# A change to a kernel

A Trainium2 kernel in Tile for eight cores. Each change is traced through the code before it is run; then its result is given, and at the end why.

## The kernel

This version passes the check below.

~~~python
import concourse.bass as bass
import concourse.tile as tile
from concourse import mybir
from concourse.libnrt import PhysicalAddress, get_dma_mask_from_physical, logical_to_physical_core_id
BF = mybir.dt.bfloat16
F32 = mybir.dt.float32
ACTF = mybir.ActivationFunctionType
OP = mybir.AluOpType
AX = mybir.AxisListType
ET = mybir.EngineType
RG = [list(range(8))]
ALL8 = ("core_a", "core_b", "hbm")
T = 858
D = 192
H = 384
NE = 64
EL = 8
FH = 768
TP = 896
TA = 512
ROWS = (128, 128, 128, 128, 128, 128, 90)
def input_shard_spec():
    return {
        "x": (ALL8, None, None, None),
        "txt": (ALL8, None, None),
        "L0_ffn_w1": (ALL8, None, None),
        "L0_ffn_b1": (ALL8, None),
        "L0_ffn_w2": (ALL8, None, None),
        "L0_ffn_b2": (ALL8, None),
    }
def to_pa(arm, rank):
    logical = arm.logical - arm.logical % 8 + rank
    return PhysicalAddress.from_phys(logical_to_physical_core_id(logical, arm.node_id_4), node_id=arm.node_id_4)
def kernel(tc, ins, outs):
    nc = tc.nc
    with (
        tc.sbuf_pool(name="c", bufs=1) as cp,
        tc.sbuf_pool(name="w", bufs=3) as wp,
        tc.psum_pool(name="ps", bufs=1) as pp,
        nc.allow_low_precision(reason="bf16 activations"),
        tc.manual_schedule(engines={ET.PE, ET.DVE, ET.Activation, ET.Pool, ET.SP}),
    ):
        body(tc, nc, ins, outs[0], cp, wp, pp)
def tok(ap, j):
    if j < 4:
        return ap[:, j:TA:4]
    if j < 6:
        return ap[:, TA + j - 4 : 768 : 2]
    return ap[:, 768:T]
def body(tc, nc, ins, out, cp, wp, pp):
    V, S, G, PE = nc.vector, nc.scalar, nc.gpsimd, nc.tensor
    PSB = {"t": 3, "s": 3, "x": 2}
    ones = cp.tile([128, 128], BF, name="ones")
    V.memset(ones[:], 1.0)
    def ps(tag, dt=F32, fill=0):
        t = pp.tile([128, 512], F32, name="ps_" + tag, tag=tag, bufs=PSB[tag])
        for _ in range(fill):
            PE.matmul(t[:, 0:128], lhsT=ones[:], rhs=ones[:], start=True, stop=True)
        return t[:].bitcast(BF) if dt == BF else t[:]
    def row(ap):
        return ap.rearrange("(o d) -> o d", o=1)
    x_sb = cp.tile([84, 8, 224], BF, name="x_sb")
    tw = cp.tile([96, 2, 768], BF, name="tw")
    P = cp.tile([128, 7, D], BF, name="P")
    clsr = cp.tile([1, 2, D], BF, name="clsr")
    tokb = cp.tile([128, D], BF, name="tokb")
    cwb = cp.tile([128, H, 4], BF, name="cwb")
    cols = cp.tile([128, 3, 3], BF, name="cols")
    cw4 = cp.tile([128, 3, 4], BF, name="cw4")
    W1a = cp.tile([128, H], BF, name="W1a")
    W1b = cp.tile([128, H], BF, name="W1b")
    W2a = cp.tile([128, H], BF, name="W2a")
    W2b = cp.tile([64, H], BF, name="W2b")
    WfX = cp.tile([128, 3, 256], BF, name="WfX")
    bfb = cp.tile([128, D], BF, name="bfb")
    bfc = cp.tile([128, 2], BF, name="bfc")
    phA = cp.tile([128, NE], BF, name="phA")
    phB = cp.tile([64, NE], BF, name="phB")
    scl = cp.tile([128, 1], BF, name="scl")
    w1e = cp.tile([97, EL, 2, FH], BF, name="w1e")
    w2e = cp.tile([128, EL, 6 * D], BF, name="w2e")
    b2r = cp.tile([1, EL, D], BF, name="b2r")
    pos = ins["L0_tok_pos_embedding"]
    txt = ins["txt"]
    col = lambda n: ins[n].rearrange("(k p) -> p k", p=128)
    phi = ins["L0_ffn_phi"].rearrange("d n o -> d (n o)")
    W1, W2, bf = ins["L0_attn_W1"], ins["L0_attn_W2"], ins["L0_attn_bf"]
    nc.sync.dma_start(out=x_sb[:], in_=ins["x"][0].rearrange("c (y i) w -> (c y) i w", i=8))
    nc.scalar.dma_start(out=tw[:], in_=ins["L0_tok_w"].rearrange("(k p) f -> p k f", p=96))
    zer = cp.tile([1, 128], BF, name="zer")
    V.memset(zer[:], 0.0)
    tiny = cp.tile([1, 8], F32, name="tiny")
    V.memset(tiny[:], 1.0)
    S.sqrt(tiny[:, 6:7], tiny[:, 7:8])
    ident = cp.tile([128, 128], BF, name="ident")
    G.memset(ident[:], 0.0)
    G.affine_select(
        out=ident[:], in_=ident[:], compare_op=OP.not_equal, fill=1.0, base=0,
        pattern=[[-1, 128]], channel_multiplier=1,
    )
    V.memset(P[:, 4:7, :], 0.0)
    nc.sync.dma_start(out=P[:, 0:4, :], in_=pos[0, 0:512, :].rearrange("(p a) d -> p a d", a=4))
    nc.sync.dma_start(out=phA[:], in_=phi[0:128])
    nc.sync.dma_start(out=cwb[:], in_=ins["L0_attn_conv_w"].rearrange("(u c) o k -> u (c o) k", u=1).broadcast_to([128, H, 4]))
    nc.sync.dma_start(out=P[0:96, 4:6, :], in_=pos[0, 512:704, :].rearrange("(p a) d -> p a d", a=2))
    nc.sync.dma_start(out=P[96:109, 4:6, :], in_=pos[0, 704:730, :].rearrange("(p a) d -> p a d", a=2))
    nc.sync.dma_start(out=W1a[:], in_=W1[0:128])
    nc.sync.dma_start(out=W1b[0:64], in_=W1[128:192])
    nc.sync.dma_start(out=W1b[64:128], in_=W1[128:192])
    nc.sync.dma_start(out=W2a[:], in_=W2[0:128])
    nc.sync.dma_start(out=W2b[:], in_=W2[128:192])
    for i, n in enumerate(("L0_attn_conv_b", "L0_attn_b1", "L0_attn_b2")):
        nc.sync.dma_start(out=cols[:, i, :], in_=col(n))
    nc.sync.dma_start(out=cw4[:], in_=ins["L0_attn_conv_w"].rearrange("(m p) o k -> p m (o k)", p=128))
    nc.sync.dma_start(out=WfX[:, :, 0:D], in_=ins["L0_attn_Wf"].rearrange("(k p) f -> p k f", p=128))
    nc.sync.dma_start(out=bfb[:], in_=row(bf).broadcast_to([128, D]))
    nc.gpsimd.dma_start(out=tokb[:], in_=row(ins["L0_tok_b"]).broadcast_to([128, D]))
    nc.gpsimd.dma_start(out=phB[:], in_=phi[128:192])
    nc.gpsimd.dma_start(out=clsr[:, 0, :], in_=ins["L0_tok_cls_token"][0])
    nc.gpsimd.dma_start(out=clsr[:, 1, :], in_=pos[0, 0:1, :])
    nc.gpsimd.dma_start(out=P[0:90, 6, :], in_=txt[0, 38:128, :])
    nc.gpsimd.dma_start(out=P[109:112, 4:6, :], in_=txt[0, 0:6, :].rearrange("(p a) d -> p a d", a=2))
    nc.gpsimd.dma_start(out=P[112:128, 4:6, :], in_=txt[0, 6:38, :].rearrange("(p a) d -> p a d", a=2))
    nc.gpsimd.dma_start(out=scl[:], in_=row(ins["L0_ffn_scale"]).broadcast_to([128, 1]))
    nc.sync.dma_start(out=bfc[:, 0:1], in_=bf[0:128].rearrange("(p o) -> p o", o=1))
    nc.sync.dma_start(out=bfc[0:64, 1:2], in_=bf[128:192].rearrange("(p o) -> p o", o=1))
    for q in range(2):
        es = slice(q * 4, q * 4 + 4)
        nc.sync.dma_start(
            out=w1e[0:96, es].rearrange("p e k f -> p (e k) f"),
            in_=ins["L0_ffn_w1"][es].rearrange("e (k p) f -> p (e k) f", p=96),
        )
        nc.sync.dma_start(
            out=w2e[:, es], in_=ins["L0_ffn_w2"][es].rearrange("e (p c) d -> p e (c d)", p=128)
        )
        if q == 0:
            nc.sync.dma_start(out=w1e[96:97, :, 1, :], in_=ins["L0_ffn_b1"].rearrange("(o e) f -> o e f", o=1))
            nc.sync.dma_start(out=b2r[:], in_=ins["L0_ffn_b2"].rearrange("(o e) d -> o e d", o=1))
    mhalf = cp.tile([128, 7], F32, name="mhalf")
    V.memset(mhalf[:], -0.5)
    xA = cp.tile([128, 3 + T], BF, name="xA")
    xB = cp.tile([128, 3 + T], BF, name="xB")
    V.memset(xA[:, 0:3], 0.0)
    V.memset(xB[:, 0:3], 0.0)
    agT = cp.tile([128, 3, TP], BF, name="agT")
    V.memset(agT[:, :, T:], 0.0)
    xr = cp.tile([97, 2, 32, EL], BF, name="xr")
    V.memset(xr[:], 0.0)
    V.memset(xr[96:97, 1, 0:8, :], 1.0)
    h1b = cp.tile([128, 7, 256], BF, name="h1b")
    V.memset(h1b[:, 6, D:], 0.0)
    PT = cp.tile([128, 3, 1 + 28 * 27], BF, name="PT")
    V.memset(PT[:, :, 0:1], 0.0)
    xb = cp.tile([84, 28, 64], BF, name="xb")
    for q in range(2):
        (V.tensor_copy, S.copy)[q](
            out=xb[:, q * 14 : q * 14 + 14, :].bitcast(F32).rearrange("p b (i j) -> p b i j", i=8),
            in_=x_sb[:].bitcast(F32)[:, :, q * 56 : q * 56 + 56].rearrange("p i (b j) -> p b i j", j=4),
        )
    twb = cp.tile([96, 2, 6, 128], BF, name="twb")
    for k in range(2):
        (V.tensor_copy, S.copy)[k](
            out=twb[:, k].bitcast(F32).rearrange("p q (x i j) -> p q i x j", x=2, i=8),
            in_=tw[:, k].bitcast(F32).rearrange("p (q i x j) -> p q i x j", q=6, i=8, x=2),
        )
    sqA = cp.tile([128, NE], BF, name="sqA")
    sqB = cp.tile([64, NE], BF, name="sqB")
    G.tensor_tensor(out=sqA[:], in0=phA[:], in1=phA[:], op=OP.mult)
    G.tensor_tensor(out=sqB[:], in0=phB[:], in1=phB[:], op=OP.mult)
    crow = cp.tile([1, D], F32, name="crow")
    G.tensor_tensor(out=crow[:], in0=clsr[:, 0, :], in1=clsr[:, 1, :], op=OP.add)
    W1cA = cp.tile([128, 4, H], BF, name="W1cA")
    W1cB = cp.tile([128, 2, H], BF, name="W1cB")
    cwT = cp.tile([128, 4, H], BF, name="cwT")
    bc = lambda w, n: w.unsqueeze(1).broadcast_to([w.shape[0], n, H])
    G.tensor_tensor(
        out=W1cB[0:64], in0=cwb[0:64].rearrange("p c k -> p k c")[:, 0:4:2, :], in1=bc(W1b[0:64], 2), op=OP.mult
    )
    PTv = PT[:, :, 1:].rearrange("p c (y b) -> p c y b", y=28)
    twT = cp.tile([128, 6, D], BF, name="twT")
    def tw_tr(h, eng):
        pt = ps("t", BF)
        for q in range(3):
            for k in range(2):
                PE.transpose(
                    pt[:, q * D + k * 96 : q * D + k * 96 + 96], twb[:, k, h * 3 + q, :], ident[0:96, 0:96]
                )
        eng(out=twT[:, h * 3 : h * 3 + 3, :], in_=pt[:, 0 : 3 * D].rearrange("p (q d) -> p q d", q=3))
    for g, (lo, hi, tag, eng) in enumerate(
        ((0, 9, "s", V.tensor_copy), (9, 18, "s", S.copy), (18, 23, "s", V.tensor_copy), (23, 27, "x", S.copy))
    ):
        pt = ps(tag, BF, fill=26 if g == 0 else 0)
        for bx in range(lo, hi):
            q = bx - lo
            PE.transpose(
                pt[:, q * 84 : q * 84 + 84], xb[:, bx : bx + 2, :].rearrange("p b f -> p (b f)"), ident[0:84, 0:84]
            )
        if g == 1:
            tw_tr(0, S.copy)
        eng(
            out=PTv[:, :, :, lo:hi],
            in_=pt[:, 0 : (hi - lo) * 84].rearrange("p (b c y) -> p c y b", b=hi - lo, c=3),
        )
    tw_tr(1, V.tensor_copy)
    for a, b, k in ((0, 4, 128), (4, 6, 109)):
        V.tensor_tensor(
            out=P[0:k, a:b, :], in0=P[0:k, a:b, :], in1=tokb[0:k].unsqueeze(1).broadcast_to([k, b - a, D]), op=OP.add
        )
    h1 = cp.tile([128, 7, D], BF, name="h1")
    st = cp.tile([128, 7, 6], F32, name="st")
    mv = cp.tile([128, 7, 2], F32, name="mv")
    rs = cp.tile([128, 7], F32, name="rs")
    sd = cp.tile([128, 7], F32, name="sd")
    xn = cp.tile([128, 7, D], BF, name="xn")
    hp = {}
    def s1_mm(j, fill=0):
        pt = ps("t", fill=fill)[:, 0:D]
        PE_pos = lambda start: PE.matmul(pt, lhsT=ident[:], rhs=P[:, j, :], start=start, stop=True)
        if j == 6:
            PE_pos(True)
        else:
            m = 128 if j < 4 else 109
            base, step = (j, 4) if j < 4 else (TA + j - 4, 2)
            if m < 128:
                PE.matmul(pt, lhsT=ident[:], rhs=P[:, j, :], start=True, stop=False)
            for c in range(3):
                for dy in range(2):
                    s0 = base + dy * 27
                    PE.matmul(
                        pt[0:m], lhsT=PT[:, c, s0 : s0 + step * (m - 1) + 1 : step], rhs=twT[:, c * 2 + dy, :],
                        start=(m == 128 and c == 0 and dy == 0), stop=(m < 128 and c == 2 and dy == 1),
                    )
            if m == 128:
                PE_pos(False)
        hp[j] = pt
    def s1_st(j):
        if j == 0:
            V.tensor_copy(out=hp[0][0:1], in_=crow[:])
        V.bn_stats(st[:, j, :], hp[j])
        S.copy(out=h1[:, j, :], in_=hp[j])
        V.bn_aggr(mv[:, j, :], st[:, j, :])
    def s1_rs(lo, hi):
        V.tensor_scalar(out=rs[:, lo:hi], in0=mv[:, lo:hi, 1], scalar1=1e-5, scalar2=None, op0=OP.add)
        G.tensor_tensor(out=rs[:, lo:hi], in0=rs[:, lo:hi], in1=mhalf[:, lo:hi], op=OP.pow)
    def s1_hb(b):
        n = 2 if b < 3 else 1
        sl = slice(2 * b, 2 * b + n)
        G.tensor_tensor(
            out=h1b[:, sl, 0:D], in0=h1[:, sl, :], in1=bfb[:].unsqueeze(1).broadcast_to([128, n, D]), op=OP.add
        )
    def s1_norm(j):
        V.tensor_scalar(
            out=xn[:, j, :], in0=h1[:, j, :], scalar1=mv[:, j, 0:1],
            scalar2=rs[:, j : j + 1], op0=OP.subtract, op1=OP.mult,
        )
    def s1_tr(lo, hi, fill=0):
        pa, pb = ps("x", BF, fill), ps("s", BF)
        for j in range(lo, hi):
            c = slice((j - lo) * 128, (j - lo + 1) * 128)
            PE.transpose(pa[:, c], xn[:, j, 0:128], ident[:])
        for j in range(lo, hi):
            c = slice((j - lo) * 128, (j - lo + 1) * 128)
            PE.transpose(pb[0:64, c], xn[:, j, 128:192], ident[:])
        for l, h in ((lo, hi),) if lo == 0 else ((4, 6), (6, 7)):
            t0, n = ((0, 512), None, (512, 256), (768, 90))[l // 2]
            a = h - l
            s0 = (l - lo) * 128
            f = lambda ap: ap[:, s0 : s0 + n].rearrange("p (a q) -> p a q", a=a)
            w = lambda ap, c: ap[:, c + t0 : c + t0 + n].rearrange("p (q a) -> p a q", a=a)
            V.tensor_copy(out=w(xA, 3), in_=f(pa))
            S.copy(out=w(xB[0:64], 3), in_=f(pb[0:64]))
            S.copy(out=w(xB[64:128], 2), in_=f(pb[0:64]))
    cbt = cp.tile([128, 3], F32, name="cbt")
    b2c = cp.tile([128, 3], F32, name="b2c")
    nb1 = cp.tile([128, 3], F32, name="nb1")
    cw3 = cp.tile([128, 3, 3], F32, name="cw3")
    cv = cp.tile([128, 3, 3], BF, name="cv")
    def conv_wA():
        V.tensor_tensor(out=W1cA[:], in0=cwT[:], in1=bc(W1a[:], 4), op=OP.mult)
    def conv_wB():
        V.tensor_tensor(out=W1cB[64:128], in0=cwT[64:128, 1:4:2, :], in1=bc(W1b[64:128], 2), op=OP.mult)
    def conv_bias():
        G.tensor_scalar(out=nb1[:], in0=cols[:, 1, :], scalar1=-1.0, scalar2=None, op0=OP.mult)
        G.tensor_copy(out=cw3[:, 2, :], in_=cw4[:, :, 0])
        G.tensor_tensor(out=cw3[:, 1, :], in0=cw3[:, 2, :], in1=cw4[:, :, 1], op=OP.add)
        G.tensor_tensor(out=cw3[:, 0, :], in0=cw3[:, 1, :], in1=cw4[:, :, 2], op=OP.add)
        G.tensor_tensor(
            out=cv[:].rearrange("p m t -> p t m"), in0=cw3[:], in1=nb1[:].unsqueeze(1).broadcast_to([128, 3, 3]),
            op=OP.mult,
        )
        G.tensor_tensor(out=cbt[:], in0=cw3[:, 0, :], in1=cw4[:, :, 3], op=OP.add)
        G.tensor_tensor(out=cbt[:], in0=cbt[:], in1=cols[:, 1, :], op=OP.mult)
        G.tensor_tensor(out=cbt[:], in0=cbt[:], in1=cols[:, 0, :], op=OP.add)
        G.tensor_copy(out=b2c[:], in_=cols[:, 2, :])
    def s2(m, c0, c1, fill=0):
        n = c1 - c0
        ms = slice(m * 128, m * 128 + 128)
        pg = ps("s", fill=fill)
        PE.matmul(pg[:, 0:n], lhsT=W2a[:, ms], rhs=xA[:, 3 + c0 : 3 + c1], start=True, stop=False)
        PE.matmul(pg[:, 0:n], lhsT=W2b[:, ms], rhs=xB[0:64, 3 + c0 : 3 + c1], start=False, stop=True)
        pa = ps("s")
        for tap in range(4):
            PE.matmul(
                pa[:, 0:n], lhsT=W1cA[:, tap, ms], rhs=xA[:, c0 + tap : c1 + tap], start=(tap == 0), stop=False
            )
        if c0 == 0:
            PE.matmul(pa[:, 0:3], lhsT=ident[:], rhs=cv[:, m, :], start=False, stop=False)
        for i in range(2):
            PE.matmul(
                pa[:, 0:n], lhsT=W1cB[:, i, ms], rhs=xB[:, c0 + 2 * i : c1 + 2 * i], start=False, stop=(i == 1)
            )
        g_sb = wp.tile([128, 512], BF, name="g_sb")
        a_sb = wp.tile([128, 512], BF, name="a_sb")
        S.activation(g_sb[:, 0:n], pg[:, 0:n], ACTF.Silu, bias=b2c[:, m : m + 1])
        S.activation(a_sb[:, 0:n], pa[:, 0:n], ACTF.Silu, bias=cbt[:, m : m + 1])
        V.tensor_tensor(out=agT[:, m, c0:c1], in0=a_sb[:, 0:n], in1=g_sb[:, 0:n], op=OP.mult)
    phcA = cp.tile([128, NE], BF, name="phcA")
    phcB = cp.tile([64, NE], BF, name="phcB")
    rn = cp.tile([128, NE], F32, name="rn")
    pm = cp.tile([128, NE], F32, name="pm")
    def phi_prep():
        pn = ps("x")
        for o, (a, b) in ((0, (sqA, sqB)), (NE, (phA, phB))):
            PE.matmul(pn[:, o : o + NE], lhsT=ones[:, 0:128], rhs=a[:], start=True, stop=False)
            PE.matmul(pn[:, o : o + NE], lhsT=ones[0:64, 0:128], rhs=b[:], start=False, stop=True)
        V.tensor_scalar(out=rn[:], in0=pn[:, 0:NE], scalar1=1e-24, scalar2=None, op0=OP.max)
        S.sqrt(rn[:], rn[:])
        S.copy(out=pm[:], in_=pn[:, NE : 2 * NE])
    def phi_prep2():
        for w, p, k in ((phcA, phA, 128), (phcB, phB, 64)):
            V.scalar_tensor_tensor(
                out=w[:], in0=pm[0:k], scalar=-1.0 / D, in1=p[:], op0=OP.mult, op1=OP.add
            )
        V.reciprocal(rn[:], rn[:])
        for w, k in ((phcA, 128), (phcB, 64)):
            V.scalar_tensor_tensor(
                out=w[:], in0=w[:], scalar=scl[0:k], in1=rn[0:k], op0=OP.mult, op1=OP.mult
            )
    WfTA = cp.tile([128, H], BF, name="WfTA")
    WfTB = cp.tile([64, H], BF, name="WfTB")
    bfp = cp.tile([128, NE], F32, name="bfp")
    def wf_tr():
        pa = ps("s", BF)
        pb = pa[:, 512:1024]
        for m in range(3):
            PE.transpose(pa[:, m * 128 : m * 128 + 128], WfX[:, m, 0:128], ident[:])
            PE.transpose(pb[0:64, m * 128 : m * 128 + 128], WfX[:, m, 128:192], ident[:])
        V.tensor_copy(out=WfTA[:], in_=pa[:, 0:H])
        S.copy(out=WfTB[:], in_=pb[0:64, 0:H])
    def wf_phi():
        pw = ps("x")
        for m in range(3):
            o = pw[:, m * NE : m * NE + NE]
            PE.matmul(o, lhsT=WfTA[:, m * 128 : m * 128 + 128], rhs=phcA[:], start=True, stop=False)
            PE.matmul(o, lhsT=WfTB[:, m * 128 : m * 128 + 128], rhs=phcB[:], start=False, stop=True)
        o = pw[:, 3 * NE : 4 * NE]
        PE.matmul(o, lhsT=bfc[:, 0:1].broadcast_to([128, 128]), rhs=phcA[:], start=True, stop=False)
        PE.matmul(o, lhsT=bfc[0:64, 1:2].broadcast_to([64, 128]), rhs=phcB[:], start=False, stop=True)
        V.tensor_copy(out=WfX[:, :, D:], in_=pw[:, 0 : 3 * NE].rearrange("p (m e) -> p m e", m=3))
        V.tensor_copy(out=bfp[:], in_=o)
    def u1(lo, hi):
        pu = ps("x")
        for j in range(lo, hi):
            o = pu[0 : ROWS[j], (j - lo) * NE : (j - lo + 1) * NE]
            PE.matmul(o, lhsT=tok(xA[:, 3:], j), rhs=phcA[:], start=True, stop=False)
            PE.matmul(o, lhsT=tok(xB[0:64, 3:], j), rhs=phcB[:], start=False, stop=True)
        for j in range(lo, hi):
            k = ROWS[j]
            V.scalar_tensor_tensor(
                out=h1b[0:k, j, D:], in0=pu[0:k, (j - lo) * NE : (j - lo + 1) * NE], scalar=sd[0:k, j : j + 1],
                in1=bfp[0:k], op0=OP.mult, op1=OP.add,
            )
    h2 = cp.tile([128, 7, D], BF, name="h2")
    st2 = cp.tile([128, 7, 6], F32, name="st2")
    mv2 = cp.tile([128, 7, 2], F32, name="mv2")
    s2t = cp.tile([128, 7], F32, name="s2t")
    q2 = cp.tile([128, 7], F32, name="q2")
    xn2 = cp.tile([128, 7, D], BF, name="xn2")
    L = cp.tile([128, 7, NE], BF, name="L")
    h2p = {}
    def s3_mm(j, ms):
        if ms[0] == 0:
            h2p[j] = ps("x" if j == 3 else "t")[:, 0:256]
        pt = h2p[j]
        if ms[0] == 0:
            PE.matmul(pt, lhsT=ident[:], rhs=h1b[:, j, :], start=True, stop=False)
        for m in ms:
            l = tok(agT[:, m], j) if j < 6 else agT[:, m, 768:TP]
            PE.matmul(pt, lhsT=l, rhs=WfX[:, m, :], start=False, stop=(m == 2))
    def s3_stat(lo, hi):
        js = slice(lo, hi)
        for j in range(lo, hi):
            V.bn_stats(st2[:, j, :], h2p[j][:, 0:D])
            S.copy(out=h2[:, j, :], in_=h2p[j][:, 0:D])
        for j in range(lo, hi):
            V.bn_aggr(mv2[:, j, :], st2[:, j, :])
        V.tensor_scalar(out=q2[:, js], in0=mv2[:, js, 1], scalar1=1e-5, scalar2=1e-24, op0=OP.add, op1=OP.mult)
        V.scalar_tensor_tensor(
            out=q2[:, js], in0=mv2[:, js, 1], scalar=float(D), in1=q2[:, js], op0=OP.mult, op1=OP.max
        )
        G.tensor_tensor(out=s2t[:, js], in0=q2[:, js], in1=mhalf[:, js], op=OP.pow)
    def s3_L(j):
        V.tensor_scalar(out=L[:, j, :], in0=h2p[j][:, D:], scalar1=s2t[:, j : j + 1], scalar2=None, op0=OP.mult)
    def s3_norm(j, eng=V):
        eng.tensor_scalar(
            out=xn2[:, j, :], in0=h2[:, j, :], scalar1=mv2[:, j, 0:1], scalar2=s2t[:, j : j + 1],
            op0=OP.subtract, op1=OP.mult,
        )
    mx = cp.tile([NE, 2], F32, name="mx")
    nmx = cp.tile([NE, 2], F32, name="nmx")
    sm = cp.tile([NE, 2], F32, name="sm")
    eT = cp.tile([NE, TP], BF, name="eT")
    dk = cp.tile([128, 7, NE], BF, name="dk")
    xsE = cp.tile([NE, 2, D], BF, name="xsE")
    GR = ((0, 4), (4, 7))
    LT = {}
    def lt(g, fill=0):
        lo, hi = GR[g]
        pt = LT[g] = ps("x", BF, fill)
        for j in range(lo, hi):
            k = ROWS[j]
            PE.transpose(pt[0:NE, (j - lo) * 128 : (j - lo) * 128 + k], L[0:k, j, :], ident[0:k, 0:k])
    def lt_n(g):
        return sum(ROWS[j] for j in range(*GR[g]))
    def lt_max(g):
        V.reduce_max(mx[:, g : g + 1], LT[g][0:NE, 0 : lt_n(g)], axis=AX.X)
        V.tensor_scalar(out=nmx[:, g : g + 1], in0=mx[:, g : g + 1], scalar1=-1.0, scalar2=None, op0=OP.mult)
    def lt_exp(g):
        lo, n = GR[g][0] * 128, lt_n(g)
        S.activation(
            eT[:, lo : lo + n], LT[g][0:NE, 0:n], ACTF.Exp, bias=nmx[:, g : g + 1], accum_out=sm[:, g : g + 1]
        )
    def disp1(g, cp1, fill=0):
        lo, hi = GR[g]
        pd = ps("s", BF, fill)
        for j in range(lo, hi):
            k = ROWS[j]
            PE.transpose(pd[0:k, j * NE : (j + 1) * NE], eT[:, j * 128 : j * 128 + k], ident[0:NE, 0:NE])
        if hi == 7:
            cp1(out=dk[:, lo:6, :], in_=pd[:, lo * NE : 6 * NE].rearrange("p (j n) -> p j n", n=NE))
            cp1(out=dk[0:90, 6, :], in_=pd[0:90, 6 * NE : 7 * NE])
        else:
            cp1(out=dk[:, lo:hi, :], in_=pd[:, lo * NE : hi * NE].rearrange("p (j n) -> p j n", n=NE))
    def disp2(g, cp2, fill=0):
        lo, hi = GR[g]
        px = ps("s", fill=fill)
        for j in range(lo, hi):
            k = ROWS[j]
            PE.matmul(
                px[0:NE, 0:D], lhsT=dk[0:k, j, :], rhs=xn2[0:k, j, :], start=(j == lo), stop=(j == hi - 1)
            )
        cp2(out=xsE[:, g, :], in_=px[0:NE, 0:D])
    cm = cp.tile([128, 7], F32, name="cm")
    ce = cp.tile([128, 7, NE], F32, name="ce")
    cs = cp.tile([128, 7], F32, name="cs")
    cn = cp.tile([128, 7, NE], BF, name="cn")
    cT = cp.tile([NE, TP], BF, name="cT")
    def b7(ap, g):
        lo, hi = GR[g]
        return ap[:, lo:hi].unsqueeze(2).broadcast_to([128, hi - lo, NE])
    def comb_max():
        V.reduce_max(cm[:], L[:], axis=AX.X)
        G.tensor_tensor(out=ce[:], in0=L[:], in1=cm[:].unsqueeze(2).broadcast_to([128, 7, NE]), op=OP.subtract)
    def comb_exp():
        S.activation(ce[:], ce[:], ACTF.Exp)
    def comb2(g, eng):
        js = slice(*GR[g])
        V.reduce_sum(cs[:, js], ce[:, js, :], axis=AX.X)
        V.reciprocal(cs[:, js], cs[:, js])
        eng.tensor_tensor(out=cn[:, js, :], in0=ce[:, js, :], in1=b7(cs, g), op=OP.mult)
    def comb_tr(g, eng):
        lo, hi = GR[g]
        pt = ps("s", BF)
        for j in range(lo, hi):
            PE.transpose(pt[0:NE, (j - lo) * 128 : (j - lo + 1) * 128], cn[:, j, :], ident[:])
        eng(out=cT[:, lo * 128 : hi * 128], in_=pt[0:NE, 0 : (hi - lo) * 128])
    phi_prep()
    s1_mm(0, fill=3)
    S.copy(out=cwT[:], in_=cwb[:].rearrange("p c k -> p k c"))
    s1_mm(1)
    s1_st(0)
    s1_st(1)
    s1_rs(0, 2)
    s1_mm(2)
    s1_st(2)
    s1_mm(3)
    s1_st(3)
    s1_rs(2, 4)
    s1_norm(0)
    s1_norm(1)
    conv_wA()
    conv_bias()
    s1_norm(2)
    s1_norm(3)
    conv_wB()
    s1_mm(4)
    s1_mm(5)
    s1_mm(6)
    S.activation(tiny[:, 0:1], tiny[:, 1:2], ACTF.Silu)
    wf_tr()
    s1_tr(0, 4, fill=2)
    s1_st(4)
    s1_st(5)
    s1_rs(4, 6)
    s1_st(6)
    s1_rs(6, 7)
    phi_prep2()
    s2(0, 0, TA, fill=8)
    for j in range(4, 7):
        s1_norm(j)
    V.reciprocal(sd[:], rs[:])
    s1_hb(0)
    s1_hb(1)
    s1_hb(2)
    s1_hb(3)
    s2(1, 0, TA)
    s1_tr(4, 7)
    wf_phi()
    s2(2, 0, TA)
    u1(0, 4)
    s2(0, TA, T)
    u1(4, 7)
    for j in range(4):
        s3_mm(j, (0, 1, 2))
    s3_stat(0, 2)
    s3_stat(2, 4)
    s2(1, TA, T)
    s3_L(0)
    s3_L(1)
    s3_L(2)
    s3_L(3)
    s2(2, TA, T)
    S.activation(tiny[:, 2:3], tiny[:, 3:4], ACTF.Exp)
    lt(0)
    for j in range(4, 7):
        s3_mm(j, (0, 1))
    for j in range(4, 7):
        s3_mm(j, (2,))
    lt_max(0)
    lt_exp(0)
    s3_stat(4, 6)
    s3_stat(6, 7)
    disp1(0, S.copy, fill=8)
    s3_norm(0)
    s3_norm(1)
    s3_norm(2)
    s3_L(4)
    s3_L(5)
    s3_L(6)
    lt(1, fill=16)
    s3_norm(3)
    lt_max(1)
    lt_exp(1)
    nm = cp.tile([NE, 1], F32, name="nm")
    ff = cp.tile([NE, 2], F32, name="ff")
    fs = cp.tile([NE, 2], F32, name="fs")
    tot = cp.tile([NE, 1], F32, name="tot")
    diag = cp.tile([NE, 2, NE], BF, name="diag")
    V.tensor_tensor(out=nm[:], in0=nmx[:, 0:1], in1=nmx[:, 1:2], op=OP.min)
    S.activation(ff[:], mx[:], ACTF.Exp, bias=nm[:])
    for j in range(4, 7):
        s3_norm(j)
    disp2(0, V.tensor_copy)
    comb_max()
    disp1(1, V.tensor_copy, fill=5)
    comb_exp()
    S.activation(tiny[:, 4:5], tiny[:, 5:6], ACTF.Gelu)
    V.tensor_tensor(out=fs[:], in0=ff[:], in1=sm[:], op=OP.mult)
    V.tensor_tensor(out=tot[:], in0=fs[:, 0:1], in1=fs[:, 1:2], op=OP.add)
    V.reciprocal(tot[:], tot[:])
    for g in range(2):
        V.tensor_scalar(
            out=diag[:, g, :], in0=ident[0:NE, 0:NE], scalar1=ff[:, g : g + 1], scalar2=tot[:],
            op0=OP.mult, op1=OP.mult,
        )
    disp2(1, V.tensor_copy)
    xsT = cp.tile([96, 2, NE], BF, name="xsT")
    px = ps("s")
    for k in range(2):
        for g in range(2):
            PE.matmul(
                px[0:96, k * NE : (k + 1) * NE], lhsT=xsE[:, g, k * 96 : k * 96 + 96], rhs=diag[:, g, :],
                start=(g == 0), stop=(g == 1),
            )
    V.tensor_copy(out=xsT[:], in_=px[0:96, 0 : 2 * NE].rearrange("p (k n) -> p k n", k=2))
    ya = cp.tile([NE, D], BF, name="ya")
    ys = cp.tile([8, EL, D], BF, name="ys")
    y = cp.tile([128, 8, D], BF, name="y")
    PIECES = (
        (0, 2, 0, 64, 0, 4), (0, 2, 64, 128, 0, 4), (2, 4, 0, 128, 2, 4), (4, 6, 0, 128, TA, 2), (6, 8, 0, 45, 768, 2),
    )
    yall = [cp.tile([pc[3] - pc[2], 7, 2, D], BF, name=f"yall{i}") for i, pc in enumerate(PIECES)]
    fl = lambda ap: ap.rearrange("p a d -> p (a d)")
    with tc.collective(replica_groups=RG, shared_outs=[xr[0:96, :, 0:8, :], ya[:]] + [t[:] for t in yall], sems=7) as cc:
        inc = cc.remote_dma_broadcast_einops(
            xr[0:96, :, 0:8, :], xsT[:], remote_sem=cc.sems[0], rearrange="R p k (S e) -> S p k R e"
        )
        cc.wait_inc(cc.sems[0], inc, acquire=[xr[0:96, :, 0:8, :]])
        def y_lhs(s):
            if s < 6:
                return ident[:], cT[:, s * 128 : (s + 1) * 128], h2[:, s, :]
            return ident[0:90, s - 6 : 90 : 2], cT[:, 768 + s - 6 : T : 2], h2[0:90, 6, :]
        yp = {}
        def y_pre(b):
            yp[b] = ps("t" if b < 3 else "x")
            for i in range(2):
                l, _, r = y_lhs(2 * b + i)
                PE.matmul(yp[b][0 : l.shape[1], i * D : i * D + D], lhsT=l, rhs=r, start=(i == 0), stop=False)
        hs = cp.tile([128, 2, 6, 128], BF, name="hs")
        hT = cp.tile([128, EL, 6, 8], BF, name="hT")
        def l1(q, h, fill=0):
            pt = ps("t" if (q, h) != (1, 1) else "x", fill=fill)
            for k in range(2):
                for e4 in range(4):
                    e, pr = q * 4 + e4, 96 + k
                    PE.matmul(
                        pt[e4 * 32 : e4 * 32 + 32, 0:384],
                        lhsT=xr[0:pr, k, :, e],
                        rhs=w1e[0:pr, e, k, :].rearrange("k (p c) -> k c p", c=6)[:, 3 * h : 3 * h + 3, :],
                        start=(k == 0), stop=(k == 1), tile_position=(0, e4 * 32),
                    )
            S.activation(
                hs[:, q, 3 * h : 3 * h + 3, :].rearrange("p c f -> p (c f)"), pt[:, 0:384], ACTF.Gelu
            )
        def l1_tr(q, h):
            pt = ps("x" if h else "s", BF)
            for i in range(3):
                PE.transpose(pt[:, i * 128 : i * 128 + 128], hs[:, q, 3 * h + i, :], ident[:])
            V.tensor_copy(
                out=hT[:, 4 * q : 4 * q + 4, 3 * h : 3 * h + 3, :].rearrange("p e c b -> p c e b"),
                in_=pt[:, 0:384].rearrange("p (c e b) -> p c e b", c=3, e=4)[:, :, :, 0:8],
            )
        py = {}
        def l2(q, cs_):
            if 6 in cs_:
                py[q] = (ps("s"), ps("s" if q else "t"))
            for c in cs_:
                for e4 in range(4):
                    e = q * 4 + e4
                    PE.matmul(
                        py[q][e4 % 2][e4 * 32 : e4 * 32 + 8, 0:D],
                        lhsT=ones[0:1, 0:8] if c == 6 else hT[:, e, c, :],
                        rhs=b2r[:, e, :] if c == 6 else w2e[:, e, c * D : (c + 1) * D],
                        start=(c == 6), stop=(c == 5), tile_position=(0, e4 * 32),
                    )
        def ys_out(q):
            for e4 in range(4):
                e = q * 4 + e4
                (V.tensor_copy if e4 % 2 else S.copy)(out=ys[:, e, :], in_=py[q][e4 % 2][e4 * 32 : e4 * 32 + 8, 0:D])
        l1(0, 0, fill=8)
        l1(0, 1)
        l1(1, 0)
        comb2(0, V)
        l1_tr(0, 0)
        l1(1, 1)
        l1_tr(0, 1)
        l2(0, (6, 0, 1, 2, 3, 4, 5))
        l1_tr(1, 0)
        ys_out(0)
        l2(1, (6, 0, 1, 2))
        l1_tr(1, 1)
        l2(1, (3, 4, 5))
        ys_out(1)
        comb2(1, V)
        comb_tr(0, S.copy)
        comb_tr(1, V.tensor_copy)
        inc = cc.remote_dma_broadcast_einops(
            ya[:], ys[:], remote_sem=cc.sems[1], rearrange="R S e d -> S (R e) d"
        )
        cc.wait_inc(cc.sems[1], inc, acquire=[ya[:]])
        for b in range(4):
            y_pre(b)
        for b in range(4):
            k = 128 if b < 3 else 45
            for i in range(2):
                _, l, _ = y_lhs(2 * b + i)
                PE.matmul(yp[b][0:k, i * D : i * D + D], lhsT=l, rhs=ya[:], start=False, stop=(i == 1))
            (S.copy if b % 2 else V.tensor_copy)(
                out=y[0:k, 2 * b : 2 * b + 2, :], in_=yp[b][0:k, 0 : 2 * D].rearrange("p (a d) -> p a d", a=2)
            )
        for arm in tc.SwitchCoreId([ET.Pool, ET.SP]):
            rank = arm.logical % 8
            me = arm.pa
            if rank:
                root = to_pa(arm, 0)
                for i, (lo, hi, p0, p1, _, _) in enumerate(PIECES):
                    cc.remote_dma(
                        fl(yall[i][:, rank - 1]), fl(y[p0:p1, lo:hi, :]), remote_sem=cc.sems[2 + i],
                        pid=root.pnc, routing_id=root.rid,
                        dma_engine_mask=get_dma_mask_from_physical(me.phys, root.phys),
                    )
            else:
                cc.wait_entry_barrier(synchronizes=[yall[0][:]])
                inc = sum(
                    bin(get_dma_mask_from_physical(to_pa(arm, r).phys, me.phys)).count("1") for r in range(1, 8)
                )
                for i in range(5):
                    cc.wait_inc(cc.sems[2 + i], inc, acquire=[yall[i][:]])
                for own in (True, False):
                    for i, (lo, hi, p0, p1, t0, step) in enumerate(PIECES):
                        base, a = (0, t0) if step == 4 else (t0, 0)
                        if own and i == 1:
                            continue
                        if own and i == 0:
                            p1 = 128
                        dst = out[slice(0, 1) if own else slice(1, 8), base + p0 * step : base + p1 * step, :].rearrange(
                            "b (p a) d -> p b a d", a=step
                        )[:, :, a : a + 2, :]
                        src = y[p0:p1, lo:hi, :].unsqueeze(1) if own else yall[i][:]
                        nc.sync.dma_start(
                            out=dst.rearrange("p b a d -> p b (a d)"), in_=src.rearrange("p b a d -> p b (a d)")
                        )
~~~

## The check

Each version is built for the chip and then run in the instruction-level simulator with its race detector on. The run must end, and the outputs must be finite and agree with the reference within bounds. A version can fail by a data race, a semaphore race, a deadlock, NaN or inf, wrong values, a read of memory that it has not written, or a refusal by the build. The simulator fills memory that was never written with NaN and refuses most reads of bytes that still belong to an earlier tile. Tile gives a tile its slot at its first write; tiles of one tag take their slots in the order in which the code first writes them, while other ready work may be reordered; a deadlock over slots is found when the kernel is built. The race detector takes semaphore waits and drains, with what follows from them, as order. Queue order serves between TensorE's matmuls and transposes, except in the row-tile case below; on another engine it does not order a compute instruction's write after an earlier compute instruction's read, whatever the distance. It also counts as data races, when nothing orders them, two engines on one PSUM bank and 32-partition quadrant, reads included; two matmuls from different row tiles of one tiling mode into one bank and quadrant; and two Pool instructions in which different Q7 cores both read or both write the same 16 partitions, the cores being counted from each operand's start partition. A wait on an engine's compute instruction covers its earlier compute instructions. Most reads of SBUF or PSUM bytes last written under another tensor's name are refused, padding included.

## Change 1, to the kernel above

~~~diff
--- before.py
+++ after.py
@@ -195,17 +195,17 @@
             PE.transpose(
                 pt[:, q * 84 : q * 84 + 84], xb[:, bx : bx + 2, :].rearrange("p b f -> p (b f)"), ident[0:84, 0:84]
             )
-        if g == 1:
-            tw_tr(0, S.copy)
         eng(
             out=PTv[:, :, :, lo:hi],
             in_=pt[:, 0 : (hi - lo) * 84].rearrange("p (b c y) -> p c y b", b=hi - lo, c=3),
         )
+    tw_tr(0, S.copy)
     tw_tr(1, V.tensor_copy)
-    for a, b, k in ((0, 4, 128), (4, 6, 109)):
+    def pos_add(a, b, k):
         V.tensor_tensor(
             out=P[0:k, a:b, :], in0=P[0:k, a:b, :], in1=tokb[0:k].unsqueeze(1).broadcast_to([k, b - a, D]), op=OP.add
         )
+    pos_add(0, 4, 128)
     h1 = cp.tile([128, 7, D], BF, name="h1")
     st = cp.tile([128, 7, 6], F32, name="st")
     mv = cp.tile([128, 7, 2], F32, name="mv")
@@ -236,8 +236,11 @@
     def s1_st(j):
         if j == 0:
             V.tensor_copy(out=hp[0][0:1], in_=crow[:])
-        V.bn_stats(st[:, j, :], hp[j])
-        S.copy(out=h1[:, j, :], in_=hp[j])
+        if j < 4:
+            V.bn_stats(st[:, j, :], hp[j])
+            S.copy(out=h1[:, j, :], in_=hp[j])
+        else:
+            V.bn_stats(st[:, j, :], h1[:, j, :])
         V.bn_aggr(mv[:, j, :], st[:, j, :])
     def s1_rs(lo, hi):
         V.tensor_scalar(out=rs[:, lo:hi], in0=mv[:, lo:hi, 1], scalar1=1e-5, scalar2=None, op0=OP.add)
@@ -275,8 +278,10 @@
     nb1 = cp.tile([128, 3], F32, name="nb1")
     cw3 = cp.tile([128, 3, 3], F32, name="cw3")
     cv = cp.tile([128, 3, 3], BF, name="cv")
-    def conv_wA():
-        V.tensor_tensor(out=W1cA[:], in0=cwT[:], in1=bc(W1a[:], 4), op=OP.mult)
+    def conv_wA(h):
+        V.tensor_tensor(
+            out=W1cA[:, 2 * h : 2 * h + 2], in0=cwT[:, 2 * h : 2 * h + 2], in1=bc(W1a[:], 2), op=OP.mult
+        )
     def conv_wB():
         V.tensor_tensor(out=W1cB[64:128], in0=cwT[64:128, 1:4:2, :], in1=bc(W1b[64:128], 2), op=OP.mult)
     def conv_bias():
@@ -340,7 +345,7 @@
     WfTB = cp.tile([64, H], BF, name="WfTB")
     bfp = cp.tile([128, NE], F32, name="bfp")
     def wf_tr():
-        pa = ps("s", BF)
+        pa = ps("x", BF)
         pb = pa[:, 512:1024]
         for m in range(3):
             PE.transpose(pa[:, m * 128 : m * 128 + 128], WfX[:, m, 0:128], ident[:])
@@ -394,9 +399,8 @@
             S.copy(out=h2[:, j, :], in_=h2p[j][:, 0:D])
         for j in range(lo, hi):
             V.bn_aggr(mv2[:, j, :], st2[:, j, :])
-        V.tensor_scalar(out=q2[:, js], in0=mv2[:, js, 1], scalar1=1e-5, scalar2=1e-24, op0=OP.add, op1=OP.mult)
-        V.scalar_tensor_tensor(
-            out=q2[:, js], in0=mv2[:, js, 1], scalar=float(D), in1=q2[:, js], op0=OP.mult, op1=OP.max
+        V.tensor_scalar(
+            out=q2[:, js], in0=mv2[:, js, 1], scalar1=float(D), scalar2=1e-24 * 1e-5, op0=OP.mult, op1=OP.max
         )
         G.tensor_tensor(out=s2t[:, js], in0=q2[:, js], in1=mhalf[:, js], op=OP.pow)
     def s3_L(j):
@@ -441,7 +445,7 @@
             cp1(out=dk[0:90, 6, :], in_=pd[0:90, 6 * NE : 7 * NE])
         else:
             cp1(out=dk[:, lo:hi, :], in_=pd[:, lo * NE : hi * NE].rearrange("p (j n) -> p j n", n=NE))
-    def disp2(g, cp2, fill=0):
+    def disp2(g, fill=0):
         lo, hi = GR[g]
         px = ps("s", fill=fill)
         for j in range(lo, hi):
@@ -449,7 +453,7 @@
             PE.matmul(
                 px[0:NE, 0:D], lhsT=dk[0:k, j, :], rhs=xn2[0:k, j, :], start=(j == lo), stop=(j == hi - 1)
             )
-        cp2(out=xsE[:, g, :], in_=px[0:NE, 0:D])
+        return px
     cm = cp.tile([128, 7], F32, name="cm")
     ce = cp.tile([128, 7, NE], F32, name="ce")
     cs = cp.tile([128, 7], F32, name="cs")
@@ -458,11 +462,13 @@
     def b7(ap, g):
         lo, hi = GR[g]
         return ap[:, lo:hi].unsqueeze(2).broadcast_to([128, hi - lo, NE])
-    def comb_max():
-        V.reduce_max(cm[:], L[:], axis=AX.X)
-        G.tensor_tensor(out=ce[:], in0=L[:], in1=cm[:].unsqueeze(2).broadcast_to([128, 7, NE]), op=OP.subtract)
-    def comb_exp():
-        S.activation(ce[:], ce[:], ACTF.Exp)
+    def comb_max(g):
+        js = slice(*GR[g])
+        V.reduce_max(cm[:, js], L[:, js, :], axis=AX.X)
+        G.tensor_tensor(out=ce[:, js, :], in0=L[:, js, :], in1=b7(cm, g), op=OP.subtract)
+    def comb_exp(g):
+        js = slice(*GR[g])
+        S.activation(ce[:, js, :], ce[:, js, :], ACTF.Exp)
     def comb2(g, eng):
         js = slice(*GR[g])
         V.reduce_sum(cs[:, js], ce[:, js, :], axis=AX.X)
@@ -470,42 +476,44 @@
         eng.tensor_tensor(out=cn[:, js, :], in0=ce[:, js, :], in1=b7(cs, g), op=OP.mult)
     def comb_tr(g, eng):
         lo, hi = GR[g]
-        pt = ps("s", BF)
+        pt = ps("t", BF)
         for j in range(lo, hi):
             PE.transpose(pt[0:NE, (j - lo) * 128 : (j - lo + 1) * 128], cn[:, j, :], ident[:])
         eng(out=cT[:, lo * 128 : hi * 128], in_=pt[0:NE, 0 : (hi - lo) * 128])
+    S.copy(out=cwT[:], in_=cwb[:].rearrange("p c k -> p k c"))
     phi_prep()
-    s1_mm(0, fill=3)
-    S.copy(out=cwT[:], in_=cwb[:].rearrange("p c k -> p k c"))
+    s1_mm(0, fill=5)
     s1_mm(1)
     s1_st(0)
     s1_st(1)
     s1_rs(0, 2)
     s1_mm(2)
     s1_st(2)
+    conv_wA(0)
     s1_mm(3)
     s1_st(3)
     s1_rs(2, 4)
     s1_norm(0)
     s1_norm(1)
-    conv_wA()
-    conv_bias()
+    pos_add(4, 6, 109)
+    conv_wB()
     s1_norm(2)
     s1_norm(3)
-    conv_wB()
     s1_mm(4)
     s1_mm(5)
     s1_mm(6)
     S.activation(tiny[:, 0:1], tiny[:, 1:2], ACTF.Silu)
-    wf_tr()
-    s1_tr(0, 4, fill=2)
+    for j in range(4, 7):
+        S.copy(out=h1[:, j, :], in_=hp[j])
+    conv_bias()
+    conv_wA(1)
+    s1_tr(0, 4, fill=12)
     s1_st(4)
     s1_st(5)
-    s1_rs(4, 6)
     s1_st(6)
-    s1_rs(6, 7)
+    s1_rs(4, 7)
     phi_prep2()
-    s2(0, 0, TA, fill=8)
+    s2(0, 0, TA, fill=7)
     for j in range(4, 7):
         s1_norm(j)
     V.reciprocal(sd[:], rs[:])
@@ -514,9 +522,10 @@
     s1_hb(2)
     s1_hb(3)
     s2(1, 0, TA)
+    wf_tr()
     s1_tr(4, 7)
+    s2(2, 0, TA)
     wf_phi()
-    s2(2, 0, TA)
     u1(0, 4)
     s2(0, TA, T)
     u1(4, 7)
@@ -525,10 +534,8 @@
     s3_stat(0, 2)
     s3_stat(2, 4)
     s2(1, TA, T)
-    s3_L(0)
-    s3_L(1)
-    s3_L(2)
-    s3_L(3)
+    for j in range(4):
+        s3_L(j)
     s2(2, TA, T)
     S.activation(tiny[:, 2:3], tiny[:, 3:4], ACTF.Exp)
     lt(0)
@@ -538,16 +545,17 @@
         s3_mm(j, (2,))
     lt_max(0)
     lt_exp(0)
-    s3_stat(4, 6)
-    s3_stat(6, 7)
-    disp1(0, S.copy, fill=8)
+    comb_max(0)
+    s3_stat(4, 7)
+    disp1(0, S.copy, fill=10)
+    comb_exp(0)
     s3_norm(0)
     s3_norm(1)
     s3_norm(2)
     s3_L(4)
     s3_L(5)
     s3_L(6)
-    lt(1, fill=16)
+    lt(1, fill=22)
     s3_norm(3)
     lt_max(1)
     lt_exp(1)
@@ -555,43 +563,41 @@
     ff = cp.tile([NE, 2], F32, name="ff")
     fs = cp.tile([NE, 2], F32, name="fs")
     tot = cp.tile([NE, 1], F32, name="tot")
-    diag = cp.tile([NE, 2, NE], BF, name="diag")
     V.tensor_tensor(out=nm[:], in0=nmx[:, 0:1], in1=nmx[:, 1:2], op=OP.min)
     S.activation(ff[:], mx[:], ACTF.Exp, bias=nm[:])
     for j in range(4, 7):
         s3_norm(j)
-    disp2(0, V.tensor_copy)
-    comb_max()
-    disp1(1, V.tensor_copy, fill=5)
-    comb_exp()
-    S.activation(tiny[:, 4:5], tiny[:, 5:6], ACTF.Gelu)
+    px0 = disp2(0)
+    disp1(1, V.tensor_copy, fill=8)
     V.tensor_tensor(out=fs[:], in0=ff[:], in1=sm[:], op=OP.mult)
+    comb_max(1)
     V.tensor_tensor(out=tot[:], in0=fs[:, 0:1], in1=fs[:, 1:2], op=OP.add)
     V.reciprocal(tot[:], tot[:])
-    for g in range(2):
-        V.tensor_scalar(
-            out=diag[:, g, :], in0=ident[0:NE, 0:NE], scalar1=ff[:, g : g + 1], scalar2=tot[:],
-            op0=OP.mult, op1=OP.mult,
-        )
-    disp2(1, V.tensor_copy)
+    V.tensor_scalar(out=ff[:], in0=ff[:], scalar1=tot[:], scalar2=None, op0=OP.mult)
+    S.activation(xsE[:, 0, :], px0[0:NE, 0:D], ACTF.Copy, scale=ff[:, 0:1])
+    comb_exp(1)
+    S.activation(tiny[:, 4:5], tiny[:, 5:6], ACTF.Gelu)
+    px1 = disp2(1, fill=4)
+    V.tensor_scalar(out=xsE[:, 1, :], in0=px1[0:NE, 0:D], scalar1=ff[:, 1:2], scalar2=None, op0=OP.mult)
     xsT = cp.tile([96, 2, NE], BF, name="xsT")
-    px = ps("s")
+    px = ps("s", fill=4)
     for k in range(2):
         for g in range(2):
             PE.matmul(
-                px[0:96, k * NE : (k + 1) * NE], lhsT=xsE[:, g, k * 96 : k * 96 + 96], rhs=diag[:, g, :],
+                px[0:96, k * NE : (k + 1) * NE], lhsT=xsE[:, g, k * 96 : k * 96 + 96], rhs=ident[0:NE, 0:NE],
                 start=(g == 0), stop=(g == 1),
             )
     V.tensor_copy(out=xsT[:], in_=px[0:96, 0 : 2 * NE].rearrange("p (k n) -> p k n", k=2))
     ya = cp.tile([NE, D], BF, name="ya")
     ys = cp.tile([8, EL, D], BF, name="ys")
     y = cp.tile([128, 8, D], BF, name="y")
-    PIECES = (
-        (0, 2, 0, 64, 0, 4), (0, 2, 64, 128, 0, 4), (2, 4, 0, 128, 2, 4), (4, 6, 0, 128, TA, 2), (6, 8, 0, 45, 768, 2),
-    )
-    yall = [cp.tile([pc[3] - pc[2], 7, 2, D], BF, name=f"yall{i}") for i, pc in enumerate(PIECES)]
+    NEAR = ((0, 4, 128, 0, 4), (4, 6, 128, TA, 2), (6, 8, 45, 768, 2))
+    FAR = ((0, 2, 128, 0, 4), (2, 4, 128, 2, 4), (4, 6, 128, TA, 2), (6, 8, 45, 768, 2))
+    ynear = [cp.tile([pc[2], 3, pc[1] - pc[0], D], BF, name=f"ynear{i}") for i, pc in enumerate(NEAR)]
+    yfar = [cp.tile([pc[2], 4, pc[1] - pc[0], D], BF, name=f"yfar{i}") for i, pc in enumerate(FAR)]
+    yall = ynear + yfar
     fl = lambda ap: ap.rearrange("p a d -> p (a d)")
-    with tc.collective(replica_groups=RG, shared_outs=[xr[0:96, :, 0:8, :], ya[:]] + [t[:] for t in yall], sems=7) as cc:
+    with tc.collective(replica_groups=RG, shared_outs=[xr[0:96, :, 0:8, :], ya[:]] + [t[:] for t in yall], sems=9) as cc:
         inc = cc.remote_dma_broadcast_einops(
             xr[0:96, :, 0:8, :], xsT[:], remote_sem=cc.sems[0], rearrange="R p k (S e) -> S p k R e"
         )
@@ -623,7 +629,7 @@
                 hs[:, q, 3 * h : 3 * h + 3, :].rearrange("p c f -> p (c f)"), pt[:, 0:384], ACTF.Gelu
             )
         def l1_tr(q, h):
-            pt = ps("x" if h else "s", BF)
+            pt = ps("x" if (q, h) == (1, 1) else "t", BF)
             for i in range(3):
                 PE.transpose(pt[:, i * 128 : i * 128 + 128], hs[:, q, 3 * h + i, :], ident[:])
             V.tensor_copy(
@@ -632,8 +638,6 @@
             )
         py = {}
         def l2(q, cs_):
-            if 6 in cs_:
-                py[q] = (ps("s"), ps("s" if q else "t"))
             for c in cs_:
                 for e4 in range(4):
                     e = q * 4 + e4
@@ -647,21 +651,26 @@
             for e4 in range(4):
                 e = q * 4 + e4
                 (V.tensor_copy if e4 % 2 else S.copy)(out=ys[:, e, :], in_=py[q][e4 % 2][e4 * 32 : e4 * 32 + 8, 0:D])
-        l1(0, 0, fill=8)
+        py[0] = (ps("s"), ps("s"))
+        py[1] = (ps("s"), None)
+        comb2(0, V)
+        comb2(1, V)
+        l1(0, 0, fill=14)
         l1(0, 1)
         l1(1, 0)
-        comb2(0, V)
+        l1(1, 1)
+        l2(0, (6,))
+        py[1] = (py[1][0], ps("x"))
+        l2(1, (6,))
         l1_tr(0, 0)
-        l1(1, 1)
         l1_tr(0, 1)
-        l2(0, (6, 0, 1, 2, 3, 4, 5))
+        l2(0, (0, 1, 2))
         l1_tr(1, 0)
+        l2(0, (3, 4, 5))
+        l1_tr(1, 1)
         ys_out(0)
-        l2(1, (6, 0, 1, 2))
-        l1_tr(1, 1)
-        l2(1, (3, 4, 5))
+        l2(1, (0, 1, 2, 3, 4, 5))
         ys_out(1)
-        comb2(1, V)
         comb_tr(0, S.copy)
         comb_tr(1, V.tensor_copy)
         inc = cc.remote_dma_broadcast_einops(
@@ -678,35 +687,46 @@
             (S.copy if b % 2 else V.tensor_copy)(
                 out=y[0:k, 2 * b : 2 * b + 2, :], in_=yp[b][0:k, 0 : 2 * D].rearrange("p (a d) -> p a d", a=2)
             )
+        def store(b0, nb, piece, src):
+            lo, hi, k, t0, step = piece
+            base, a = (0, t0) if step == 4 else (t0, 0)
+            dst = out[b0 : b0 + nb, base : base + k * step, :].rearrange("b (p a) d -> p b a d", a=step)
+            nc.sync.dma_start(
+                out=dst[:, :, a : a + hi - lo, :].rearrange("p b a d -> p b (a d)"),
+                in_=src.rearrange("p b a d -> p b (a d)"),
+            )
+        def runs(ranks):
+            got = []
+            for slot, r in enumerate(ranks):
+                if got and got[-1][0] + got[-1][2] == r:
+                    got[-1][2] += 1
+                else:
+                    got.append([r, slot, 1])
+            return got
         for arm in tc.SwitchCoreId([ET.Pool, ET.SP]):
             rank = arm.logical % 8
-            me = arm.pa
+            pas = [to_pa(arm, r) for r in range(8)]
+            root = pas[0]
+            dies = [[r for r in range(1, 8) if (pas[r].die_id == root.die_id) == same] for same in (True, False)]
+            mask = [get_dma_mask_from_physical(pas[r].phys, root.phys) if r else 0 for r in range(8)]
+            kinds = ((dies[0], NEAR, ynear, cc.sems[2:5]), (dies[1], FAR, yfar, cc.sems[5:9]))
             if rank:
-                root = to_pa(arm, 0)
-                for i, (lo, hi, p0, p1, _, _) in enumerate(PIECES):
-                    cc.remote_dma(
-                        fl(yall[i][:, rank - 1]), fl(y[p0:p1, lo:hi, :]), remote_sem=cc.sems[2 + i],
-                        pid=root.pnc, routing_id=root.rid,
-                        dma_engine_mask=get_dma_mask_from_physical(me.phys, root.phys),
-                    )
+                for ranks, pieces, bufs, sems in kinds:
+                    if rank in ranks:
+                        for (lo, hi, k, _, _), buf, sem in zip(pieces, bufs, sems):
+                            cc.remote_dma(
+                                fl(buf[:, ranks.index(rank)]), fl(y[0:k, lo:hi, :]), remote_sem=sem,
+                                pid=root.pnc, routing_id=root.rid, dma_engine_mask=mask[rank],
+                            )
             else:
-                cc.wait_entry_barrier(synchronizes=[yall[0][:]])
-                inc = sum(
-                    bin(get_dma_mask_from_physical(to_pa(arm, r).phys, me.phys)).count("1") for r in range(1, 8)
-                )
-                for i in range(5):
-                    cc.wait_inc(cc.sems[2 + i], inc, acquire=[yall[i][:]])
-                for own in (True, False):
-                    for i, (lo, hi, p0, p1, t0, step) in enumerate(PIECES):
-                        base, a = (0, t0) if step == 4 else (t0, 0)
-                        if own and i == 1:
-                            continue
-                        if own and i == 0:
-                            p1 = 128
-                        dst = out[slice(0, 1) if own else slice(1, 8), base + p0 * step : base + p1 * step, :].rearrange(
-                            "b (p a) d -> p b a d", a=step
-                        )[:, :, a : a + 2, :]
-                        src = y[p0:p1, lo:hi, :].unsqueeze(1) if own else yall[i][:]
-                        nc.sync.dma_start(
-                            out=dst.rearrange("p b a d -> p b (a d)"), in_=src.rearrange("p b a d -> p b (a d)")
-                        )
+                cc.wait_entry_barrier(synchronizes=[ynear[0][:]])
+                for ranks, pieces, bufs, sems in kinds:
+                    for buf, sem in zip(bufs, sems):
+                        cc.wait_inc(sem, sum(bin(mask[r]).count("1") for r in ranks), acquire=[buf[:]])
+                for piece in FAR:
+                    lo, hi, k, _, _ = piece
+                    store(0, 1, piece, y[0:k, lo:hi, :].unsqueeze(1))
+                for ranks, pieces, bufs, sems in kinds:
+                    for piece, buf in zip(pieces, bufs):
+                        for r, slot, n in runs(ranks):
+                            store(r, n, piece, buf[:, slot : slot + n])
~~~

### Trace

1. Hunks, in diff order.
   - `tw_tr(0, S.copy)` leaves the `g == 1` trip and follows the loop (tag "t", `twT`). The positional add becomes `pos_add`, called for `P[:,0:4]` at once and for `P[0:109,4:6]` later.
   - `s1_st` reads `h1` instead of PSUM for j of 4 to 6. `conv_wA` is halved. `wf_tr` takes tag "x". `s3_stat` has a shorter clamp.
   - `disp2` returns its PSUM tile. `comb_max`/`comb_exp` go per group. `comb_tr` uses "t".
   - The call list is reordered; fill counts change; `wf_tr` now follows `s2(1, 0, TA)`; `diag` is dropped and `xsE` is scaled in evacuation.
   - `PIECES` becomes `NEAR`/`FAR` with `ynear`/`yfar`, and `sems` goes from 7 to 9.
   - `l1_tr` tags change, `py` is created ahead, and `l2` is split. The final exchange and the stores are rewritten.

2. Front part. Tag "t" (3 slots) is first written by `tw_tr(0)`, `tw_tr(1)`, hp0, hp1, hp2 and so on. hp1 needs the slot of `tw_tr(0)`, released by an S.copy placed earlier. Is `twT` ready before `s1_mm(0)`? Both `tw_tr` calls precede it. Does anything read `P[:,4:6]` before its add? Its first reader is `s1_mm(4)`, and `pos_add(4, 6, 109)` stands before that. Closed.

3. Statistics for j = 4..6. `S.copy(out=h1[:, j, :], in_=hp[j])` runs for j = 4, 5, 6 after `s1_mm(6)`, and `s1_st(4)` reads `h1[:, 4, :]` later. All 128 rows exist: `P` rows 90 to 127 of slot 6 were set to zero, and the matmul writes the whole 128 by 192. The three hp tiles fill "t": hp4, hp5 and hp6 wait for hp1, hp2 and hp3, whose readers come earlier. `V.bn_stats` on bf16 SBUF costs only rounding already carried by `h1`. Does `s1_rs(4, 7)` precede its users? `s1_norm(4..6)` and `V.reciprocal(sd[:], rs[:])` come after it; all seven columns are then written by (0,2), (2,4), (4,7).

4. Convolution weights. `conv_wA(0)` writes taps 0 and 1, and `conv_wA(1)` taps 2 and 3; `cwT` is copied before `phi_prep`. `s2(0, 0, TA)` is the first reader of `W1cA`, after both halves. `conv_wB` starts all its operands at partition 64, so its two SBUF inputs share a quadrant. `conv_bias` precedes the first reader of `cv`, `cbt` and `b2c` as well. Its Pool operands start at partition 0, so each Q7 core keeps its own partitions.

5. `wf_tr` on "x" (2 slots). The first writes go: loop g=3, `phi_prep`, `s1_tr(0,4)`, `wf_tr`, `s1_tr(4,7)`, `wf_phi`, `u1(0,4)`. Could one need a slot whose reader is later in the code? `wf_tr` needs that of `phi_prep`, read before `s1_mm(0)`; `s1_tr(4,7)` needs that of `s1_tr(0,4)`, evacuated inside it; `wf_phi` needs that of `wf_tr`, evacuated inside it. `WfTA`/`WfTB` precede `wf_phi`, which precedes `u1(0, 4)` (reads `bfp`) and `s3_mm` (reads `WfX[:, :, D:]`). The V and S reads of the one bank are on one tile, where Tile orders same-bank engine pairs. No cycle.

6. `s3_stat`. The old value is max(192·var, 1e-24·(var + 1e-5)); the new one is max(192·var, 1e-29). They differ only where 192·var is under about 1e-29. 1e-29 is a normal fp32 number, and its power -0.5 is about 3e14, which is finite. For var = 0 both give 1e-29. Values agree.

7. Combine weights. `comb_max(0)` reads `L[:, 0:4]` after `s3_L(3)`; `comb_max(1)` reads `L[:, 4:7]` after `s3_L(6)`. `comb_exp(g)` follows its `comb_max(g)`. `comb2(0, V)` and `comb2(1, V)` then read `ce` slices written by both. `b7(cm, g)` has the shape [128, hi-lo, 64]. Fine.

8. Dispatch scaling. V reads `ff` for `fs`, and V later overwrites `ff` in place: is write after read ordered? `tot` reads `fs`, and the `ff` write reads `tot`, so its wait on the later V instruction covers the `fs` read. `S.activation(xsE[:, 0, :], ..., ACTF.Copy, scale=ff[:, 0:1])` takes a per-partition scale, and ScalarE may read PSUM. With `xsE` carrying ff/tot, `rhs=ident[0:NE, 0:NE]` transposes and sums over g, the same algebra as `diag`.

9. Tag "s" here: `disp1(0)`, px0, `disp1(1)`, px1, px. px1 needs the slot of `disp1(0)`, read before; px takes that of `disp1(1)`, read by V's copies ahead of the `ff` write on which px0's S.activation depends, none of it waiting for px. No cycle. Fills write `t[:, 0:128]`, and each later group begins with `start=True`; the k=1 start clears bits only after the k=0 group is complete.

10. Expert part. The three "s" slots become py[0][0], py[0][1] and py[1][0], first written by `l2(0,(6,))` and `l2(1,(6,))`. They wait for px0, px1 and px, all evacuated. Does another "s" tile appear before `ys_out(1)`? `l1_tr` uses "t"/"x", `comb_tr` "t", `y_pre` "t"/"x": none.
    - "t": l1(0,0), l1(0,1), l1(1,0), then l1_tr(0,0), l1_tr(0,1), l1_tr(1,0), each after a Gelu or copy listed earlier.
    - "x": l1(1,1), py[1][1], l1_tr(1,1). The third takes the first's slot after its Gelu. `y_pre(3)` comes after that evacuation.

11. Accumulation over the split. Within one py bank e4 = 0 and 2 (or 1 and 3) sit in quadrants 0 and 2 (1 and 3). The Trainium skill's PSUM page states that `first_mm` clears bits per bank and written quadrant, so the `c == 6` starts do not touch each other, and nothing else writes those banks before c = 5. `l2(0,(0,1,2))` reads hT from l1_tr(0,0), `l2(0,(3,4,5))` from l1_tr(0,1), and `l2(1, ...)` follows l1_tr(1,1). All row tiles start at row 0. S and V in `ys_out` read different banks.

12. Exchange buffers. A partition held 5·7·2·192·2 = 26880 bytes and now holds 9216 (near) + 12288 (far) = 21504. Slots 3 and 4 match if root's die has three other ranks; the chip has two dies of four cores, as the Trainium skill's architecture page counts them. The ranks then give near slots 0..2 and far slots 0..3, all filled. `die_id` is defined off the page.

13. Semaphores. `cc.sems[2:5]` serves three near pieces, `cc.sems[5:9]` four far ones; 9 in all. A near sender increments each near semaphore by popcount(mask[rank]); root waits once for the sum over the same `ranks`. No partial threshold exists for a foreign increment to meet. Each store follows all waits, and each buffer is named in its `acquire`.

14. Stores. NEAR[0]: base 0, 512 tokens, step 4, columns 0:4. FAR[0] and FAR[1]: columns 0:2 and 2:4. The third kind: base 512, 256 tokens. The last: base 768, 45·2 = 90, ending at 858. `runs([1,2,3])` gives one run (1, slot 0, 3), `runs([4,5,6,7])` gives (4, 0, 4); scattered ranks give several runs with contiguous slots. y rows sent are 0:128, or 0:45 for columns 6:8, exactly those written.

15. Weighing. No fault was met. The riskiest new access is the held `py` set occupying all of "s"; it closes on `pt = ps("x" if (q, h) == (1, 1) else "t", BF)` and `pt = ps("t", BF)` in `comb_tr`. The remaining doubt lies in the helper attribute `die_id`. The forecast is a pass.

Verdict before the run: it passes the check (chance of passing: 86 in 100).

### Result

The version passed the check.

## Why change 1 passed

A near version read memory that it had not written, or went out of bounds:

~~~text
concourse.bass_interp.WorkerFailure: Worker process crashed during simulation: 1 (exit code 1), 2 (exit code 1), 3 (exit code 1), 4 (exit code 1), 5 (exit code 1), 6 (exit code 1), 7 (exit code 1), 8 (exit code 1)
Worker 1 raised RuntimeError: Attempt to read data for sbuf tensor twT_293 (id: 51) accessed memory that's potentially conflicting with
- twT_204 (line 180, id: 44)
(The other workers' errors are in this exception's `raised`, and on stderr.)
~~~

From that version to this one:

~~~diff
--- before.py
+++ after.py
@@ -207,45 +207,4 @@
         )
     pos_add(0, 4, 128)
-    sqA = cp.tile([128, NE], BF, name="sqA")
-    sqB = cp.tile([64, NE], BF, name="sqB")
-    G.tensor_tensor(out=sqA[:], in0=phA[:], in1=phA[:], op=OP.mult)
-    G.tensor_tensor(out=sqB[:], in0=phB[:], in1=phB[:], op=OP.mult)
-    crow = cp.tile([1, D], F32, name="crow")
-    G.tensor_tensor(out=crow[:], in0=clsr[:, 0, :], in1=clsr[:, 1, :], op=OP.add)
-    W1cA = cp.tile([128, 4, H], BF, name="W1cA")
-    W1cB = cp.tile([128, 2, H], BF, name="W1cB")
-    cwT = cp.tile([128, 4, H], BF, name="cwT")
-    bc = lambda w, n: w.unsqueeze(1).broadcast_to([w.shape[0], n, H])
-    G.tensor_tensor(
-        out=W1cB[0:64], in0=cwb[0:64].rearrange("p c k -> p k c")[:, 0:4:2, :], in1=bc(W1b[0:64], 2), op=OP.mult
-    )
-    PTv = PT[:, :, 1:].rearrange("p c (y b) -> p c y b", y=28)
-    twT = cp.tile([128, 6, D], BF, name="twT")
-    def tw_tr(h, eng):
-        pt = ps("t", BF)
-        for q in range(3):
-            for k in range(2):
-                PE.transpose(
-                    pt[:, q * D + k * 96 : q * D + k * 96 + 96], twb[:, k, h * 3 + q, :], ident[0:96, 0:96]
-                )
-        eng(out=twT[:, h * 3 : h * 3 + 3, :], in_=pt[:, 0 : 3 * D].rearrange("p (q d) -> p q d", q=3))
-    for g, (lo, hi, tag, eng) in enumerate(
-        ((0, 9, "s", V.tensor_copy), (9, 18, "s", S.copy), (18, 23, "s", V.tensor_copy), (23, 27, "x", S.copy))
-    ):
-        pt = ps(tag, BF, fill=26 if g == 0 else 0)
-        for bx in range(lo, hi):
-            q = bx - lo
-            PE.transpose(
-                pt[:, q * 84 : q * 84 + 84], xb[:, bx : bx + 2, :].rearrange("p b f -> p (b f)"), ident[0:84, 0:84]
-            )
-        eng(
-            out=PTv[:, :, :, lo:hi],
-            in_=pt[:, 0 : (hi - lo) * 84].rearrange("p (b c y) -> p c y b", b=hi - lo, c=3),
-        )
-    tw_tr(1, V.tensor_copy)
-    for a, b, k in ((0, 4, 128), (4, 6, 109)):
-        V.tensor_tensor(
-            out=P[0:k, a:b, :], in0=P[0:k, a:b, :], in1=tokb[0:k].unsqueeze(1).broadcast_to([k, b - a, D]), op=OP.add
-        )
     h1 = cp.tile([128, 7, D], BF, name="h1")
     st = cp.tile([128, 7, 6], F32, name="st")
~~~

The easiest place to break is `twT`: the change moves `tw_tr(0, S.copy)` out of the `g == 1` trip to after the loop, beside `tw_tr(1, V.tensor_copy)`. Together they write `twT[:, 0:3]` and `twT[:, 3:6]`, the whole of one tile, before `s1_mm(0)` reads `twT[:, c * 2 + dy, :]`.

The near version keeps a second copy of the preparation block, with another `twT = cp.tile([128, 6, D], BF, name="twT")`. Its loop no longer holds `tw_tr(0, S.copy)`, and after the loop only `tw_tr(1, V.tensor_copy)` stands, so the new tile gets only indices 3 to 5. The pool has `bufs=1` and both tiles have one name, so they share a slot, and indices 0 to 2 still belong to the earlier tile. The message says this: `twT_293` conflicts with `twT_204`. It does not name the reader; likely it is the first patch matmul of `s1_mm(0)`, at index 0. The deciding rule is the check's: most reads of bytes last written under another tensor's name are refused, and a matmul's read of `twT` is one of them.

The copy would also add `tokb` to `P` a second time; the run stopped without showing the effect of that. Elsewhere the held `py` tiles fit, since no other "s" tile is taken before `ys_out(1)`.

On a chip. No chip run of this version is shown, and a pass in the simulator leaves that open.

The trace in hindsight. The forecast was right. Step 2 decided the place that the near version broke: "Both `tw_tr` calls precede it" is the fact that the near version lacks for its second tile. Step 15 ranked the `py` set as riskiest instead; that closure also holds.

Step 13 is false in "Each store follows all waits". `cc.wait_inc` executes nothing by default; of the stores here, only one that reads a buffer in `acquire=` waits for that buffer's count. The four own stores read `y`, so they wait for no remote count on `cc.sems[2:5]` or `cc.sems[5:9]` and need none of these; the order still suffices.

Step 12 rested on `die_id`, whose definition is not printed; the pass settles it for the simulated run. The recounted 26880, 9216, 12288 and 21504 bytes and the nine semaphores stand.

To carry over. When a preparation step that fills part of a tile is moved out of a loop, check that every part of the tile the later matmuls read is written under that same tile, and that no second tile of the same name in a `bufs=1` pool stands between.
